# A change to a kernel

A Trainium2 kernel in raw Bass. Each change is traced through the code before it is run; then its result is given, and at the end why.

## The inputs

The reference program's inputs, by name, type and shape:

~~~text
L0_attn_hidden_states: float32 [2, 1024, 256]
L0_attn_Wqkv_w: float32 [4096, 256]
L0_attn_Wqkv_b: float32 [4096]
L0_attn_lambda_q1: float32 [128]
L0_attn_lambda_k1: float32 [128]
L0_attn_lambda_q2: float32 [128]
L0_attn_lambda_k2: float32 [128]
L0_attn_subln_w: float32 [256]
L0_attn_out_w: float32 [256, 2048]
L0_attn_out_b: float32 [256]
L0_ffn_W1: float32 [1024, 256]
L0_ffn_W2: float32 [256, 1024]
L0_ffn_W3: float32 [1024, 256]
L1_attn_Wq: float32 [256, 256]
L1_attn_bq: float32 [256]
L1_attn_Wk: float32 [256, 256]
L1_attn_bk: float32 [256]
L1_attn_Wv: float32 [256, 256]
L1_attn_bv: float32 [256]
L1_attn_Wo: float32 [256, 256]
L1_attn_bo: float32 [256]
L1_ffn_w12: float32 [8, 256, 256]
L1_ffn_w3: float32 [8, 256, 128]
L1_ffn_router_w: float32 [8, 256]
L1_ffn_expert_bias: float32 [8]
L1_ffn_sw1: float32 [1024, 256]
L1_ffn_sw2: float32 [1024, 256]
L1_ffn_sw3: float32 [256, 1024]
~~~

## The kernel

This version passes the check below. Parts that the changes do not touch are left out, as marked.

~~~python
from contextlib import ExitStack
import numpy as np
import concourse.bass as bass
from concourse import mybir
F32 = mybir.dt.float32
F32R = mybir.dt.float32r
BF16 = mybir.dt.bfloat16
ACT = mybir.ActivationFunctionType
ALU = mybir.AluOpType
AX = mybir.AxisListType
P = 128
B, T, HID = 2, 1024, 256
NT = T // P
KC = HID // P
HALF = 512
EPS = 1e-5
D0 = 128
GROUPS0 = 4
HEADS0 = 8
E0 = 2 * D0
LAMBDA_INIT = float(0.8 - 0.6 * np.exp(-0.3 * 1))
SCALE0 = float(D0 ** -0.5)
PROJ0 = 2 * D0 + 2 * 2 * D0 + E0
UNITS0 = 12
SPLIT_STEPS = (8, 9, 10, 11)
STEPS0 = 2 * NT
HEADS1, D1 = 16, 16
SLOT1 = 64
LOW_K1 = 48
# ... lines 30 to 35 stand in the diff
A_FREE = 1024
GROUPS_V, ROUNDS_V = 5, 2
MAX_ROW = 32
SCALE1 = float(D1 ** -0.5)
CH_F0, CH_SHARED, CH_ROUTED = 8, 8, 8
EXPERTS = 8
CHUNKS = CH_F0 + CH_SHARED + CH_ROUTED
QUAD = 4
FFN_COLS = 2 * KC * P + HID
def build(nc, d):
    with ExitStack() as ctx:
        program(nc, d, ctx)
def program(nc, d, ctx):
    def sem(name):
        return ctx.enter_context(nc.semaphore(name))
    def sb(name, shape, dt=F32, scope=ctx):
        return scope.enter_context(nc.sbuf_tensor(name, shape, dt))
    ps = [ctx.enter_context(nc.psum_tensor(f"ps{i}", [P, 2 * HALF], F32)) for i in range(4)]
    ring = [ps[0][:, 0:HALF], ps[0][:, HALF:], ps[1][:, 0:HALF], ps[1][:, HALF:]]
    xt_bank = [ps[2][:, 0:HALF], ps[2][:, HALF:], ps[3][:, 0:HALF], ps[3][:, HALF:]]
    X = sb("X", [P, NT, HID])
    XT_h = sb("XT_h", [P, KC, T], F32R)
    XT_l = sb("XT_l", [P, KC, T], F32R)
    ident = sb("ident", [P, P])
    ident_r = sb("ident_r", [P, P], F32R)
    mask_r = sb("mask_r", [P, P], F32R)
    rows_bc = sb("rows_bc", [P, 3, HID])
    subln = sb("subln", [P, KC])
    eps_col = sb("eps_col", [P, 1])
    bb = sb("bb", [P, 4])
    rbias = sb("rbias", [P, EXPERTS])
    first = sb("first", [P, EXPERTS])
    neglam = sb("neglam", [P, 1])
    Wa_raw = sb("Wa_raw", [P, KC, PROJ0])
    Wa_h = sb("Wa_h", [P, KC, PROJ0], F32R)
    Wa_l = sb("Wa_l", [P, KC, PROJ0], F32R)
    ba = sb("ba", [P, 6])
    bva = sb("bva", [P, E0])
    st = sb("st", [P, NT, 6])
    mv = sb("mv", [P, NT, 2])
    sd = sb("sd", [P, NT])
    rstd = sb("rstd", [P, NT])
# ... lines 78 to 89 left out
    with ExitStack() as s:
# ... lines 91 to 94 left out
        K_h = sb("K_h", [P, 2, T], F32R, s)
        K_l = sb("K_l", [P, 2, T], F32R, s)
        Q_h = sb("Q_h", [P, 2, 2, T], F32R, s)
        Q_l = sb("Q_l", [P, 2, 2, T], F32R, s)
        V_h = sb("V_h", [P, NT, E0], F32R, s)
        V_l = sb("V_l", [P, NT, E0], F32R, s)
        with ExitStack() as r:
            ones = sb("ones", [HEADS1, T], F32, r)
            zeros = sb("zeros", [2, T], F32, r)
        E1 = [sb(f"E1_{i}", [P, T], F32, s) for i in range(2)]
        E2 = [sb(f"E2_{i}", [P, T], F32, s) for i in range(2)]
        with ExitStack() as r:
            Xn = sb("Xn", [P, NT, HID], F32, r)
        PT_h = [sb(f"PT_h{i}", [P, T], F32R, s) for i in range(2)]
        PT_l = [sb(f"PT_l{i}", [P, T], F32R, s) for i in range(2)]
# ... lines 110 to 117 left out
        with ExitStack() as r:
            ramp = sb("ramp", [HEADS1, T], F32, r)
            ramp_hl = sb("ramp_hl", [HEADS1, 2, T], F32R, r)
# ... lines 121 to 125 left out
    causal = sb("causal", [P, HALF], BF16, s)
# ... lines 127 to 134 left out
    with ExitStack() as s:
        Fw_h = [sb(f"Fw_h{i}", [P, FFN_COLS], F32R, s) for i in range(QUAD)]
        Fw_l = [sb(f"Fw_l{i}", [P, FFN_COLS], F32R, s) for i in range(QUAD)]
        silu_g = [sb(f"silu_g{i}", [P, HALF], F32, s) for i in range(2)]
        Hf = [sb(f"Hf{i}", [P, T], F32, s) for i in range(2)]
        H_h = [sb(f"H_h{i}", [P, T], F32R, s) for i in range(2)]
        H_l = [sb(f"H_l{i}", [P, T], F32R, s) for i in range(2)]
# ... lines 142 to 149 left out
    with ExitStack() as s:
        QK_h = sb("QK_h", [P, 4, T], F32R, s)
        QK_l = sb("QK_l", [P, 4, T], F32R, s)
        PT = sb("PT", [P, PT_COLS], F32, s)
        QS = sb("QS", [P, 2 * Q_PAIRS, T], F32R, s)
        KS = sb("KS", [P, K_PAIRS, T], F32R, s)
# ... lines 156 to 163 left out
        masked = sb("masked", [P, RING1, HALF], F32, s)
        OTs = Wv_raw[:].rearrange("p a c n -> p (a c n)")[:, 0:HALF]
        O1T_h, O1T_l = QS[:, 0:KC], QS[:, KC:2 * KC]
# ... lines 167 to 229 left out
    y_taken = sem("y_taken")
    fw_hi = sem("fw_hi")
    fw_lo = sem("fw_lo")
    gate_mm = sem("gate_mm")
    up_mm = sem("up_mm")
    silu_done = sem("silu_done")
    gu_used = sem("gu_used")
    h_hi = sem("h_hi")
    h_lo = sem("h_lo")
    down_mm = sem("down_mm")
    rw_hi = sem("rw_hi")
    rw_lo = sem("rw_lo")
    lg_mm = sem("lg_mm")
    lg_copy = sem("lg_copy")
    lg_t = sem("lg_t")
    sig_exp = sem("sig_exp")
    rt_dve = sem("rt_dve")
    filled = sem("filled")
    wv_hi = sem("wv_hi")
    wv_lo = sem("wv_lo")
    v1_mm = sem("v1_mm")
    v1_done = sem("v1_done")
    vb_done = sem("vb_done")
    wb_hi = sem("wb_hi")
    wb_lo = sem("wb_lo")
    ramp_in = sem("ramp_in")
    rows_ready = sem("rows_ready")
    rows_out = sem("rows_out")
    u_mm = sem("u_mm")
    u_hi = sem("u_hi")
    u_lo = sem("u_lo")
    ks_in = [sem(f"ks_in{i}") for i in range(K_PAIRS)]
    qs_in = [sem(f"qs_in{i}") for i in range(Q_PAIRS)]
    a_ready = sem("a_ready")
    a_used = sem("a_used")
    nm_both = sem("nm_both")
    nm_hi = sem("nm_hi")
    nm_lo = sem("nm_lo")
    nt_ps = sem("nt_ps")
    n_done = sem("n_done")
    t_ready = sem("t_ready")
    t_used = sem("t_used")
    pv1_done = sem("pv1_done")
# ... lines 273 to 278 stand in the diff
    o1t_lo = sem("o1t_lo")
    y1_mm = sem("y1_mm")
    def pass3(pe, out, a_h, a_l, b_h, b_l, start, stop, **kw):
        nc.tensor.matmul(out, a_h, b_h, start=start, stop=False, **kw)
        nc.tensor.matmul(out, a_h, b_l, start=False, stop=False, **kw)
        return nc.tensor.matmul(out, a_l, b_h, start=False, stop=stop, **kw)
    def tile(i, n=P):
        return slice(i * n, (i + 1) * n)
    def key_span(i):
        w = (i + 1) * P
        return [(a, min(w, a + HALF)) for a in range(0, w, HALF)]
    def v_tiles(s):
        return (2 * s, 2 * s + 1) if s < 2 else (s + 2,) if s + 2 < NT else ()
    def out_bank(t, alone):
        return ps[2 if alone and t % 2 else 3][:, HALF:]
    def root_cols(a, half):
        return a.rearrange("p (h t) -> p h t", h=2)[:, :, tile(half, NT // 2)]
    def v_bank(t):
        return ps[3 - t % 2][:, HALF:HALF + E0]
    def tail0(last):
        u = [("u", i) for i in range(UNITS0)]
        if last:
            return [("t", STEPS0 - 2), ("v", STEPS0 - 3), ("t", STEPS0 - 1), ("v", STEPS0 - 2), ("r", 0), ("o", 0),
                    ("v", STEPS0 - 1)]
        return [("t", STEPS0 - 2), *u[0:2], ("v", STEPS0 - 3), *u[2:4], ("t", STEPS0 - 1), ("v", STEPS0 - 2), ("r", 0),
                *u[4:9], ("v", STEPS0 - 1), *u[9:10], ("r", 1), *u[10:]]
    def out0(s, late):
        t = 2 * (s - NT) + 1
        if s == NT - 1:
            return [] if late else [("t", 0)]
        if not NT <= s < NT + NT // 2:
            return []
        return [("t", i) for i in (t + late,) if i < NT] + [("y", t - 1 + late)]
    def bank1(i):
        return ps[i // 2][:, tile(i % 2, HALF)]
    def slot1(p):
        order = """a0 a1 t0 a2 a3 w4 a4 c0 a5 t1 a6 t2 a7 t3 a8 t4 a9 o0 t5 a10 v0 t6 m0 t7 a11 t8 a12
                   t9 a13 t10 a14 n0 a15 t11 t12 t13 a16 a17 v1 a18 t14 a19 t15 a20 t16 a21 t17 t18 a22
                   a23 t19 v2 t20 v3 t21 m1 t22 t23 n1""".split()
        tokens = [(x.rstrip("0123456789"), int(x.lstrip("abcdefghijklmnopqrstuvwxyz"))) for x in order]
        late = (("w", GROUPS_V - 1), ("c", 0), ("o", 0))
        if p == 0:
            return [t for t in tokens if t not in late]
        if p == PAIRS1 - 1:
            return [t for t in tokens if t[0] not in ("a", "m", "n")]
        return list(late) if p == PAIRS1 else tokens
# ... lines 325 to 340 left out
    def a_piece(j):
        n, k = (j // 4, j % 4) if j < 8 else (j % 2, 4 + (j - 8) // 2)
        i, a = (k, 0) if k < 4 else (4 + (k - 4) // 2, (k - 4) % 2 * HALF)
        return n, i, a, min((i + 1) * P, a + HALF)
    def t_piece(j):
        kb, n, half = (j // 4, j // 2 % 2, j % 2) if j < 16 else (4 + (j - 16) // 2, j % 2, 1)
        return n, kb, half, max(half * HALF, kb * P), (half + 1) * HALF
    T_INDEX = {t_piece(j)[:3]: j for j in range(PIECES1)}
    def v_round(r):
        found = []
        for c in range(4):
            todo = [(kb, n, q) for kb in range(NT) for n, q in ((0, c), (1, 3 - c)) if kb <= 2 * q + 1]
            found.append((c, *todo[r]))
        return found
    def v_group(k):
        return [m for r in range(k * ROUNDS_V, (k + 1) * ROUNDS_V) for m in v_round(r)]
    def v_last(p, j):
        n, kb, half = t_piece(j)[:3]
        return GROUPS_V * p + max(k for k in range(GROUPS_V) for c, b_, n_, q in v_group(k) if (b_, n_, q // 2) == (kb, n, half))
    PT_AT, PT_FREE = {}, {}
    owner, at = {}, 0
    for p in range(PAIRS1):
        for j in range(PIECES1):
            a, z = t_piece(j)[3:]
            at = at if at + z - a <= PT_COLS else 0
            blocks = range(at // P, (at + z - a) // P)
            PT_AT[p, j] = at
            PT_FREE[p, j] = max((v_last(*owner[i]) for i in blocks if i in owner), default=None)
            owner.update((i, (p, j)) for i in blocks)
            at += z - a
    LN_B = 4 * NT
    UNITS_IT = UNITS0 + NT
    R_B = 20
    STORES = 4
    TAKES = NT // 2 * (EXPERTS + 1)
    CONSTS = 8
    FILLS = 9
    block = ctx.enter_context(nc.Block())
    @block.sync
    def _(sp):
        def load_wa(g):
            sp.dma_start(Wa_raw[:], d["wa"][g]).then_inc(wa_in, 16)
# ... lines 383 to 414 stand in the diff
            sp.dma_start(Fw_raw[j % 2][:, 0:2 * KC * P], d["fa"][c]).then_inc(fw_in[j % 2], 16)
            sp.dma_start(Fw_raw[j % 2][:, 2 * KC * P:], down).then_inc(fw_in[j % 2], 16)
        def load_x(b):
            sp.dma_start(Xn[:], d["x"][b].rearrange("(t p) n -> p t n", p=P)).then_inc(x_in, 16)
        sp.dma_start(w2a[:], d["w2"]).then_inc(w2_in, 16)
        sp.dma_start(hada_raw[:], d["hada"]).then_inc(w2_in, 16)
        sp.dma_start(ramp[:], d["ramp"]).then_inc(ramp_in, 16)
        load_x(0)
        for t, src in ((ident, "ident"), (mask_raw, "mask"), (bb, "bb"), (subln, "subln")):
            sp.dma_start(t[:], d[src]).then_inc(const_in, 16)
        for t, src in ((rows_bc, "rows"), (lam_in, "lam"), (rbias, "rbias"), (first, "first")):
            sp.dma_start(t[:], d[src].partition_broadcast(P)).then_inc(const_in, 16)
        load_wa(0)
        load_ba(0)
        sp.wait_ge(w2_ready, 4)
        sp.dma_start(d["w2s"].rearrange("c p n -> p c n"), w2b[:]).then_inc(w2_out, 16)
        sp.wait_ge(rows_ready, 3)
        for r in range(2):
            sp.dma_start(d["krows"][:, r], ones[:]).then_inc(rows_out, 16)
        sp.dma_start(d["krows"][:, 2:4], ramp_hl[:].bitcast(F32)).then_inc(rows_out, 16)
        sp.dma_start(d["qrows"][0:2], zeros[:]).then_inc(rows_out, 16)
        sp.dma_start(d["qrows"][2:4], ones[0:2]).then_inc(rows_out, 16)
        sp.wait_ge(w2_out, 16)
        sp.wait_ge(rows_out, 80)
        with sp.Fori(0, B) as b:
            with sp.Fori(0, GROUPS0) as g:
                it = b * GROUPS0 + g
                sp.wait_ge(wa_lo, 4 * it + 4)
                load_wa(g + 1)
                sp.wait_ge(pj_dve, it * UNITS_IT + UNITS_IT)
                sp.nop(nofuse=True)
                sp.wait_ge(wo_lo, it + 1)
                sp.dma_start(Wo_raw[:], d["wo0"][g]).then_inc(wo_in, 16)
                load_ba(g + 1)
            with sp.Fori(0, CH_F0 // QUAD) as q:
                sp.wait_ge(pv_done, GROUPS0 * STEPS0 * (b + 1))
                for j in range(QUAD):
                    load_chunk(b, q * QUAD + j, j, d["w2s"][q * QUAD + j])
            sp.dma_start(Wv_raw[:], d["wvo"]).then_inc(wv_in, 16)
# ... lines 454 to 460 stand in the diff
            load_x(B - 1)
            for c in range(2, CH_SHARED):
                load_chunk(b, CH_F0 + c, c, d["fb"][c])
            with sp.Fori(0, CH_ROUTED // QUAD) as q:
                for j in range(QUAD):
                    e = q * QUAD + j
                    load_chunk(b, CH_F0 + CH_SHARED + e, j, d["fb"][CH_SHARED + e])
            for q in range(STORES):
                sp.wait_ge(ln_done, LN_B * b + LN_B - NT + (q + 1) * (NT // STORES))
                t = slice(q * (NT // STORES), (q + 1) * (NT // STORES))
                sp.dma_start(d["out"][b].rearrange("(t p) n -> p t n", p=P)[:, t], X[:, t]).then_inc(out_done, 16)
        sp.wait_ge(out_done, 16 * STORES * B + 1)
    @block.tensor
    def _(pe):
        def transpose_x(b, k, h):
            for j in (2 * h, 2 * h + 1):
                if k == 0:
                    pe.wait_ge(const_in, CONSTS * 16)
                    pe.wait_ge(x_in, 16 * b + 16)
                    pe.wait_ge(gu_used, 2 * CHUNKS * b + 2)
                else:
                    pe.wait_ge(ln_done, LN_B * b + NT * (k - 1) + 2 * j + 2)
                for c in range(KC):
                    for r in range(2):
                        mm = nc.tensor.transpose(xt_bank[j][:, c * 2 * P + r * P:c * 2 * P + (r + 1) * P],
                                                 (X if k else Xn)[:, 2 * j + r, tile(c)], ident[:])
                mm.then_inc(xt_ps, 1)
        def wait_xt(b, k, h=1):
            pe.wait_ge(xt_lo, LN_B // 2 * b + 4 * k + 2 * h + 2)
        def project0(it, u):
            if u == 0:
                pe.wait_ge(wa_lo, 4 * it + 4)
            if u < UNITS0:
                if u >= 4:
                    pe.wait_ge(pj_dve, UNITS_IT * it + u - 3)
                w, n = tile(u // 2), tile(u % 2, HALF)
                for c in range(KC):
                    mm = pass3(pe, ring[u % 4], Wa_h[:, c, w], Wa_l[:, c, w], XT_h[:, c, n], XT_l[:, c, n],
                               c == 0, c == KC - 1)
            else:
                t, w = u - UNITS0, slice(UNITS0 // 2 * P, PROJ0)
                if t >= 2:
# ... lines 503 to 507 left out
        def out_transpose(it, t, alone=False):
# ... lines 509 to 515 left out
        def out_product(it, t):
# ... lines 517 to 519 left out
            for c in range(4):
                mm = pass3(pe, ring[t % 2 * 2 + 1][:, 0:HID], OT_h[t % 2][:, c, :], OT_l[t % 2][:, c, :], Wo_h[:, c, :],
# ... lines 522 to 603 left out
        def gate_up(b, c, j, layer=None):
            cc = b * CHUNKS + c
            pe.wait_ge(fw_lo, cc + 3)
            for h in range(2):
# ... lines 608 to 611 left out
                for k, ready in ((0, gate_mm), (1, up_mm)):
                    for kc in range(KC):
                        w, n = tile(k * KC + kc), tile(h, HALF)
                        mm = pass3(pe, ps[2 + h][:, tile(k, HALF)], Fw_h[j][:, w], Fw_l[j][:, w],
                                   XT_h[:, kc, n], XT_l[:, kc, n], kc == 0, kc == KC - 1)
                    mm.then_inc(ready, 1)
        def down(b, c, j, expert=None):
            cc = b * CHUNKS + c
            w = slice(2 * KC * P, FFN_COLS)
            for t in range(NT):
                if t % 4 == 0:
                    pe.wait_ge(h_lo, 2 * cc + t // 4 + 5)
                if expert is not None and t % 2 == 0:
                    pe.wait_ge(y_taken, TAKES * b + NT // 2 * (expert + 1) + t // 2 + 1)
                mm = pass3(pe, ring[t // 2][:, tile(t % 2, HID)], H_h[j % 2][:, tile(t)], H_l[j % 2][:, tile(t)],
                           Fw_h[j][:, w], Fw_l[j][:, w], expert is not None, True, skip_group_check=True)
                if t in (1, 3, 5):
                    mm.then_inc(y_bank, 1)
            mm.then_inc(down_mm, 1)
        def ffn(b, layer, c0, shared, routed):
            def body(q, last, expert=None):
                for j in range(QUAD):
                    c = q * QUAD + (c0 + j)
                    if not (last and j == QUAD - 1):
                        gate_up(b, c + 1, (j + 1) % QUAD)
                    if j == 0 and expert is None:
                        pe.wait_ge(y_zero, 3 * b + 2 * layer + 1)
                    down(b, c, j, None if expert is None else expert + j)
            gate_up(b, c0, 0, layer)
            if routed:
                with pe.Fori(0, shared // QUAD) as q:
                    body(q, False)
                with pe.Fori(0, routed // QUAD - 1) as q:
                    body(q + shared // QUAD, False, q * QUAD)
                body(shared // QUAD + routed // QUAD - 1, True, routed - QUAD)
            else:
                quads(pe, shared // QUAD, body)
        def values1(b, t):
            if t == 0:
                pe.wait_ge(wv_lo, b + 1)
            if t % 4 >= 2:
                pe.wait_ge(v1_done, NT * b + t - 1)
            for c in range(KC):
                mm = pass3(pe, value1_bank(t), XT_h[:, c, tile(t)], XT_l[:, c, tile(t)], Wv_h[:, 0, c, :],
                           Wv_l[:, 0, c, :], c == 0, c == KC - 1)
            mm.then_inc(v1_mm, 1)
        def project1(b, n):
            if n == 0:
                pe.wait_ge(wb_lo, b + 1)
            if n % 4 >= 2:
                pe.wait_ge(u_lo, 8 * b + n - 1)
            r, h = unit1(n)
            w, x = tile(r // 2 + r % 2 * 2), tile(h, HALF)
            for c in range(KC):
                mm = pass3(pe, unit1_bank(n), Wb_h[:, c, w], Wb_l[:, c, w], XT_h[:, c, x], XT_l[:, c, x], c == 0, c == KC - 1)
# ... lines 667 to 676 stand in the diff
            mm = nc.tensor.matmul(bank1(j % RING1)[:, 0:z - a], QS[:, 2 * (p % Q_PAIRS) + n, tile(i)],
                                  KS[:, p % K_PAIRS, a:z], start=True, stop=True)
            mm.then_inc(a_ready, 1)
        def max_rows(b, p, half):
            G = PAIRS1 * b + p
            pe.wait_ge(nm_lo, 2 * G + half + 1)
            if half == 0 and p == 0:
                pe.wait_ge(v1_done, NT * b + NT)
            if half == 1:
                pe.wait_ge(n_done, 4 * G + 2)
            elif p >= 2:
                pe.wait_ge(o1_done, G - 1)
            for i in range(4):
                mm = nc.tensor.transpose(bank1(7)[:, tile(i)], nmax1_cols[:, 4 * half + i, :].bitcast(F32), ident[:])
            mm.then_inc(nt_ps, 1)
        def attn1_pair(b, p):
            G = PAIRS1 * b + p
            def score_piece_t(j):
                n, kb, half, a, z = t_piece(j)
                if j in (0, 1, 3):
                    pe.wait_ge(n_done, 4 * G + (1, 3, 3, 4)[j])
                if p == 0 and j < RING1:
                    pe.wait_ge(*((v1_done, NT * b + 4), (u_lo, 8 * b + 7), (u_lo, 8 * b + 8))[j])
                pe.wait_ge(t_used, PIECES1 * G + j + 1)
                bank, base = bank1(RING1 + j % RING1), z - HALF
                mm = nc.tensor.matmul(bank[:, a - base:], KS[:, p % K_PAIRS, tile(kb)], QS[:, 2 * (p % Q_PAIRS) + n, a:z],
                                      start=True, stop=True)
                if a == kb * P:
                    mm = nc.tensor.matmul(bank[:, a - base:a - base + P], mask_r[:], ident_r[:], start=False, stop=True,
                                          skip_group_check=True)
                mm.then_inc(t_ready, 1)
            def weigh_values(p, k):
                G = PAIRS1 * b + p
                last = max(T_INDEX[n, kb, q // 2] for c, kb, n, q in v_group(k))
                pe.wait_ge(t_used, PIECES1 * G + last + 1 + RING1)
                if k == 0:
                    pe.wait_ge(ots_done, G + 1)
                if k == 0 and p == 0:
                    pe.wait_ge(vb_done, NT * b + NT)
                for c, kb, n, q in v_group(k):
                    cut = P if kb == 2 * q + 1 else 0
                    j = T_INDEX[n, kb, q // 2]
                    at = PT_AT[p, j] + q * 2 * P - t_piece(j)[3]
                    mm = nc.tensor.matmul(bank1(6)[32 * c:32 * c + 32, n * 2 * P + cut:(n + 1) * 2 * P],
                                          Vs[:, kb, 2 * p + n, :], PT[:, at + cut:at + 2 * P], start=kb == 0 and n == 0, stop=True,
                                          skip_group_check=True, tile_position=(0, 32 * c))
                mm.then_inc(pv1_done, 1)
            def output(G):
                pe.wait_ge(ots_done, G + 2)
                if p < PAIRS1:
# ... lines 727 to 745 left out
        def attn1_out(b):
            pe.wait_ge(o1_done, PAIRS1 * b + PAIRS1)
# ... lines 748 to 753 left out
            for t in range(NT):
                pe.wait_ge(o1t_lo, 4 * b + t // 2 + 1)
                for c in range(KC):
                    mm = pass3(pe, ring[t // 2][:, tile(t % 2, HID)], O1T_h[:, c, tile(t)], O1T_l[:, c, tile(t)],
                               Wv_h[:, 1, c, :], Wv_l[:, 1, c, :], c == 0, c == KC - 1)
                mm.then_inc(y1_mm, 1)
        def router(b):
            pe.wait_ge(rw_lo, b + 1)
            for h in range(2):
                transpose_x(b, 3, h)
                wait_xt(b, 3, h)
                for c in range(KC):
                    n = tile(h, HALF)
# ... lines 767 to 782 left out
        with pe.Fori(0, B) as b:
# ... lines 784 to 808 left out
            for p in range(PAIRS1 + 1):
# ... lines 810 to 816 left out
    def _(act):
# ... lines 818 to 824 left out
        def split_wa(it, i):
            if i == 0:
                act.wait_ge(wa_in, 16 * it + 16)
                q = slice(2 * D0, UNITS0 // 2 * D0)
                nc.scalar.mul(Wa_raw[:, :, q], Wa_raw[:, :, q], SCALE0).then_inc(wa_scaled, 1)
                act.wait_ge(wa_scaled, it + 1)
            part = (slice(None), i // 2, tile(i % 2, PROJ0 // 2))
# ... lines 832 to 836 left out
        def take0(it, u):
            if u < UNITS0:
                act.wait_ge(pj_mm, UNITS_IT * it + u + 1)
                dst = K_h[:, u // 2, tile(u % 2, HALF)] if u < 4 else \
                    Q_h[:, (u - 4) // 4, (u - 4) // 2 % 2, tile(u % 2, HALF)]
                nc.scalar.activation(dst, ring[u % 4], ACT.Identity, bias=ba[:, u // 2:u // 2 + 1]).then_inc(pj_hi, 1)
        def out_root(it, half):
            act.wait_ge(or_var, 2 * it + half + 1)
            nc.scalar.activation(root_cols(orms[:, 1], half), root_cols(orms[:, 0], half), ACT.Sqrt).then_inc(or_act, 1)
        def out_high(it, t, alone=False):
# ... lines 847 to 894 left out
                elif kind == "o":
                    out_high(it, n, True)
                elif kind == "r":
                    if n == 1:
                        squares(STEPS0 - 1)
                    out_root(it, n)
                elif kind == "v":
                    if n == STEPS0 - 2:
                        if out:
                            act.wait_ge(y_mm, NT * it)
                        act.wait_ge(wo_scaled, KC * it + KC)
                        nc.scalar.copy(Wo_h[:], Wo_raw[:]).then_inc(wo_hi, 1)
                    squares(n - 1)
            if last:
                squares(STEPS0 - 1)
        def attn0_out(b):
            it = b * GROUPS0 + GROUPS0 - 1
            for t in range(1, NT):
                out_high(it, t, True)
                if t == 1:
                    out_root(it, 1)
                if t == NT // 2:
                    ffn_split(b, 0, 0)
        def ffn_split(b, c, j):
            cc = b * CHUNKS + c
            act.wait_ge(fw_in[j % 2], b * (CHUNKS * 16) + (c + (2 - j % 2)) * 16)
            nc.scalar.copy(Fw_h[j][:], Fw_raw[j % 2][:]).then_inc(fw_hi, 1)
        def ffn(b, c0, chunks):
            def body(q, last):
                for j in range(QUAD):
                    c = q * QUAD + (c0 + j)
                    cc = b * CHUNKS + c
                    if not (last and j == QUAD - 1):
                        ffn_split(b, c + 1, (j + 1) % QUAD)
                    act.wait_ge(down_mm, cc + 1)
                    for h in range(2):
                        act.wait_ge(gate_mm, 2 * cc + h + 1)
                        act.wait_ge(gu_used, 2 * cc + h + 1)
                        nc.scalar.activation(silu_g[h][:], ps[2 + h][:, 0:HALF], ACT.Silu).then_inc(silu_done, 1)
                        act.wait_ge(gu_used, 2 * cc + h + 3)
                        nc.scalar.copy(H_h[j % 2][:, tile(h, HALF)], Hf[j % 2][:, tile(h, HALF)]).then_inc(h_hi, 1)
            quads(act, chunks // QUAD, body)
# ... lines 937 to 952 stand in the diff
            nc.scalar.activation(QK_h[:, r, tile(h, HALF)], unit1_bank(n), ACT.Identity, bias=bb[:, r:r + 1]).then_inc(u_hi, 1)
        def max_rows(b, p, half):
            act.wait_ge(nt_ps, 2 * (PAIRS1 * b + p) + half + 1)
            for n in range(2):
                rows = slice(n * SLOT1 + MAX_ROW, n * SLOT1 + MAX_ROW + 2)
                nc.scalar.copy(QS[rows, 2 * (p % Q_PAIRS) + n, tile(half, HALF)], bank1(7)[rows]).then_inc(n_done, 1)
        def attn1_pair(b, p):
            G = PAIRS1 * b + p
            for kind, n in slot1(p):
                if kind == "t":
                    _, kb, half, a, z = t_piece(n)
                    at = a - (z - HALF)
                    if PT_FREE[p, n] is not None:
                        act.wait_ge(pv1_done, GROUPS_V * PAIRS1 * b + PT_FREE[p, n] + 1)
                    act.wait_ge(t_ready, PIECES1 * G + n + 1)
                    nc.scalar.activation(PT[:, PT_AT[p, n]:PT_AT[p, n] + z - a], bank1(RING1 + n % RING1)[:, at:], ACT.Exp,
                                         scale=SCALE1).then_inc(t_used, 1)
                elif kind == "n":
                    max_rows(b, p + 1, n)
                elif kind == "c":
                    act.wait_ge(pv1_done, GROUPS_V * G)
                    nc.scalar.copy(OTs, bank1(6)).then_inc(ots_done, 1)
        def attn1_out(b):
            for j in range(NT // 2):
                act.wait_ge(o1t_ps, 4 * b + j + 1)
                nc.scalar.copy(O1T_h[:, :, tile(j, 2 * P)],
                               xt_bank[j].rearrange("p (c n) -> p c n", c=KC)).then_inc(o1t_hi, 1)
        def router(b):
            act.wait_ge(lg_t, b + 1)
            nc.scalar.activation(ta[:], ps[1][:].rearrange("p (t n) -> p t n", t=NT)[:, :, 0:EXPERTS], ACT.Exp,
                                 scale=-1.0).then_inc(sig_exp, 1)
        for h in range(2):
            x_parts(0, 0, h)
        for i in range(4):
            split_wa(0, i)
        scale_ba(0)
        for q in range(4):
            act.wait_ge(pre_pe, q + 1)
            nc.scalar.mul(w2b[:, tile(q, 2), :], xt_bank[q].rearrange("p (c n) -> p c n", c=2),
                          float((CH_F0 * P) ** -0.5)).then_inc(w2_ready, 1)
        act.wait_ge(pre_dve, 13)
        nc.scalar.activation(lam_exp[:], lam_sum[:], ACT.Exp).then_inc(pre_act, 1)
        with act.Fori(0, B) as b:
            for u in range(UNITS0):
                take0(b * GROUPS0, u)
            attn0_group(b, 0, False, False)
            with act.Fori(1, GROUPS0 - 1) as g:
                attn0_group(b, g, True, False)
            attn0_group(b, GROUPS0 - 1, True, True)
            attn0_out(b)
            for h in range(2):
                ln_sqrt(b, 0, h)
                x_parts(b, 1, h)
            ffn(b, 0, CH_F0)
            act.wait_ge(wv_in, 16 * b + 16)
            nc.scalar.copy(Wv_h[:], Wv_raw[:]).then_inc(wv_hi, 1)
            split_wb(b)
            for h in range(2):
                ln_sqrt(b, 1, h)
            x_parts(b, 2, 0)
            for kind, n in FIRST1:
                if kind == "U":
# ... lines 1015 to 1022 stand in the diff
                elif kind == "n":
                    max_rows(b, 0, n)
            for p in range(PAIRS1 + 1):
                attn1_pair(b, p)
            act.wait_ge(rw_in, 16 * b + 16)
            nc.scalar.copy(Rw_h[:], Rw_raw[:]).then_inc(rw_hi, 1)
            attn1_out(b)
            ffn_split(b, CH_F0, 0)
            for h in range(2):
                ln_sqrt(b, 2, h)
                x_parts(b, 3, h)
            router(b)
            ffn(b, CH_F0, CH_SHARED + CH_ROUTED)
            for h in range(2):
                ln_sqrt(b, 3, h)
            for h in range(2):
                x_parts(b + 1, 0, h)
    @block.vector
    def _(dve):
        def x_parts(b, k, h):
            for j in (2 * h, 2 * h + 1):
                dve.wait_ge(xt_hi, LN_B // 2 * b + 4 * k + j + 1)
                n = tile(j, 2 * P)
                nc.vector.tensor_tensor(XT_l[:, :, n], xt_bank[j].rearrange("p (c n) -> p c n", c=KC),
                                        XT_h[:, :, n].bitcast(F32), ALU.subtract).then_inc(xt_lo, 1)
        def residual(b, k, t, y):
            return nc.vector.tensor_tensor(X[:, t, :], y, X[:, t, :], ALU.add)
        def stats(b, k, t):
            dve.wait_ge(z_done, LN_B * b + NT * k + t + 1)
            nc.vector.bn_stats(st[:, t, :], X[:, t, :]).then_inc(ln_st, 1)
        def moments(b, k, h):
            dve.wait_ge(ln_st, LN_B * b + NT * k + 4 * h + 4)
            dve.nop(nofuse=True)
            for t in range(4 * h, 4 * h + 4):
                nc.vector.bn_aggr(mv[:, t, :], st[:, t, :]).then_inc(ln_ag, 1)
        def layernorm(b, k, h):
            n = 8 * b + 2 * k + h + 1
            dve.wait_ge(ln_sd, n)
            nc.vector.reciprocal(rstd[:, tile(h, 4)], sd[:, tile(h, 4)]).then_inc(ln_rs, 1)
            dve.wait_ge(ln_rs, n)
            for t in range(4 * h, 4 * h + 4):
                nc.vector.tensor_scalar(X[:, t, :], X[:, t, :], mv[:, t, 0:1], rstd[:, t:t + 1], ALU.subtract,
# ... lines 1065 to 1080 left out
        def take0(it, u):
            h, l = (K_h, K_l) if u < 4 else (Q_h, Q_l)
            at = (slice(None), u // 2) if u < 4 else (slice(None), (u - 4) // 4, (u - 4) // 2 % 2)
            at += (tile(u % 2, HALF),)
            dve.wait_ge(pj_hi, UNITS0 * it + u + 1)
            nc.vector.scalar_tensor_tensor(out=l[at], in0=ring[u % 4], scalar=ba[:, u // 2:u // 2 + 1],
                                           in1=h[at].bitcast(F32), op0=ALU.add,
                                           op1=ALU.subtract).then_inc(pj_dve, 1)
        def out_mean(it, g, half):
            dve.wait_ge(sq_done, STEPS0 * it + (STEPS0 if half else STEPS0 - NT // 2) + 1)
            nc.vector.tensor_scalar(root_cols(orms[:, 0], half), root_cols(ssq[:, bass.ds(g % 2 * STEPS0, STEPS0)], half),
                                    1.0 / E0, EPS, ALU.mult, ALU.add).then_inc(or_var, 1)
        def out_rstd(it, half):
            dve.wait_ge(or_act, 2 * it + half + 1)
            nc.vector.reciprocal(root_cols(orstd[:], half), root_cols(orms[:, 1], half)).then_inc(or_done, 1)
            dve.wait_ge(or_done, 2 * it + half + 1)
# ... lines 1097 to 1103 left out
        def out_low(it, t, alone=False):
# ... lines 1105 to 1107 left out
        def attn0_group(b, g, out, last):
            it = b * GROUPS0 + g
            def project_out(s, late):
                for kind, t in out0(s, late) if out else ():
# ... lines 1112 to 1115 left out
                    else:
                        dve.wait_ge(y_mm, NT * (it - 1) + t + 1)
                        nc.vector.tensor_tensor(X[:, t, :], ring[t % 2 * 2 + 1][:, 0:HID], X[:, t, :],
# ... lines 1119 to 1174 left out
        def attn0_out(b):
# ... lines 1176 to 1184 left out
            add_norm(b, 0, next_tile, lambda t: residual(b, 0, t, ring[t % 2 * 2 + 1][:, 0:HID]))
# ... lines 1186 to 1188 left out
        def gated(b, c, j):
            cc = b * CHUNKS + c
            for h in range(2):
# ... lines 1192 to 1194 left out
                nc.vector.tensor_tensor(Hf[j % 2][:, tile(h, HALF)], ps[2 + h][:, HALF:], silu_g[h][:],
# ... lines 1196 to 1201 left out
        def out_tile(t):
            return ring[t // 2][:, tile(t % 2, HID)]
# ... lines 1204 to 1230 left out
        def project1(b, n):
            r, h = unit1(n)
            dve.wait_ge(u_hi, 8 * b + n + 1)
            nc.vector.scalar_tensor_tensor(out=QK_l[:, r, tile(h, HALF)], in0=unit1_bank(n), scalar=bb[:, r:r + 1],
                                           in1=QK_h[:, r, tile(h, HALF)].bitcast(F32), op0=ALU.add,
                                           op1=ALU.subtract).then_inc(u_lo, 1)
        def row_max(G, j):
            n, i, a, z = a_piece(j)
            dst = nmax1[:, i, n:n + 1] if i < 4 else nmax1_part[:, a // HALF, i - 4, n:n + 1]
            dve.wait_ge(a_ready, PIECES1 * G + j + 1)
            scores = bank1(j % RING1)[:, 0:z - a]
            if z == (i + 1) * P:
                dve.nop(nofuse=True)
                nc.vector.tensor_tensor_reduce(out=masked[:, j % RING1, 0:z - a], in0=scores, in1=causal[:, HALF - (z - a):],
# ... lines 1245 to 1248 left out
        def max_cols(G, h):
# ... lines 1250 to 1254 left out
            high, low = (nmax1_cols[:, tiles, MAX_ROW + i::SLOT1] for i in range(2))
# ... lines 1256 to 1258 left out
        def attn1_pair(b, p):
            G = PAIRS1 * b + p
            def output(G, p):
                turned = bank1(7).rearrange("p (k c e) -> p k c e", k=4, c=4)
                dve.wait_ge(o_ps, G + 1)
                nc.vector.reciprocal(rsum1[:], turned[:, :, :, D1]).then_inc(rs1_done, 1)
                dve.wait_ge(rs1_done, G + 1)
                for n in range(2):
                    dst = O1[:, :, tile(2 * p + n, D1)].rearrange("p (c k) e -> p k c e", k=2)
# ... lines 1268 to 1270 left out
                    ins = nc.vector.tensor_tensor(dst, turned[:, blocks, :, 0:D1],
                                                  rsum1[:, blocks].unsqueeze(3).to_broadcast([P, 2, 4, D1]), ALU.mult)
# ... lines 1273 to 1289 left out
        def router(b):
            for h in range(2):
                dve.wait_ge(lg_mm, 2 * b + h + 1)
                nc.vector.tensor_copy(LG[:, tile(h, HALF)], ps[0][:, tile(h, HALF)]).then_inc(lg_copy, 1)
            dve.wait_ge(sig_exp, b + 1)
            done = [0]
            def then(ins):
                done[0] += 1
                ins.then_inc(rt_dve, 1)
                dve.wait_ge(rt_dve, R_B * b + done[0])
# ... lines 1300 to 1303 left out
            def pick_first_best(vals, tmp, dst):
                then(nc.vector.tensor_reduce(tm[:], vals, AX.X, ALU.max))
                then(nc.vector.tensor_tensor(tmp, vals, over_e(tm), ALU.is_equal))
                then(nc.vector.tensor_tensor(tmp, tmp, over_t(first), ALU.mult))
# ... lines 1308 to 1322 left out
            assert done[0] == R_B
        dve.wait_ge(w2_in, 32)
        src, dst = w2a, w2b
        for n, h in enumerate((1, 2, 4)):
            v, o = (a[:].rearrange("p (g r h) n -> p g r (h n)", r=2, h=h) for a in (src, dst))
# ... lines 1328 to 1330 left out
            src, dst = dst, src
# ... lines 1332 to 1335 left out
        nc.vector.tensor_copy(w2_h[:], src[:]).then_inc(pre_hi, 1)
        dve.wait_ge(pre_hi, 1)
        nc.vector.tensor_tensor(w2_l[:], src[:], w2_h[:].bitcast(F32), ALU.subtract).then_inc(pre_dve, 1)
# ... lines 1339 to 1357 left out
        with dve.Fori(0, B) as b:
# ... lines 1359 to 1371 left out
            dve.wait_ge(filled, FILLS * b + FILLS)
            for kind, n in FIRST1:
# ... lines 1374 to 1377 left out
                elif kind == "a":
                    row_max(b * PAIRS1, n)
                elif kind == "m":
                    max_cols(b * PAIRS1, n)
            for p in range(PAIRS1 + 1):
# ... lines 1383 to 1393 left out
    def _(pool):
        def low(dst, full, high):
            return nc.gpsimd.tensor_tensor(dst, full, high.bitcast(F32), ALU.subtract)
        def split_wa(it, i):
            pool.wait_ge(wa_hi, 4 * it + i + 1)
            part = (slice(None), i // 2, tile(i % 2, PROJ0 // 2))
            low(Wa_l[part], Wa_raw[part], Wa_h[part]).then_inc(wa_lo, 1)
        def attn0_group(b, g, last):
            it = b * GROUPS0 + g
            for n in range(STEPS0):
# ... lines 1404 to 1406 left out
                pool.nop(nofuse=True)
# ... lines 1408 to 1418 left out
            pool.nop(nofuse=True)
# ... lines 1420 to 1430 left out
        def out_normalise(b, t):
            it, g = b * GROUPS0 + GROUPS0 - 1, GROUPS0 - 1
            if t % (NT // 2) == 0:
                pool.wait_ge(or_done, 2 * it + t // (NT // 2) + 1)
                pool.nop(nofuse=True)
            if t >= 2:
                pool.wait_ge(ot_ps, NT * it + t - 1)
                pool.nop(nofuse=True)
# ... lines 1439 to 1446 left out
        def add_bias(src, row):
            nc.gpsimd.tensor_tensor(X[:], src[:], rows_bc[:, row, :].unsqueeze(1).to_broadcast([P, NT, HID]),
                                    ALU.add).then_inc(xb_done, 1)
        def ffn(b, c0, chunks):
            def body(q, last):
                for j in range(QUAD):
# ... lines 1453 to 1455 left out
                    for h in range(2):
                        n = tile(h, HALF)
                        pool.wait_ge(h_hi, 2 * (b * CHUNKS + c) + h + 1)
                        low(H_l[j % 2][:, n], Hf[j % 2][:, n], H_h[j % 2][:, n]).then_inc(h_lo, 1)
                    if c0 == 0 and c < len(fills):
                        nc.gpsimd.memset(*fills[c]).then_inc(filled, 1)
            fills = [(nmax1_cols[:].bitcast(F32), 0.0), (Vs[:], 1.0)] + \
                [(a[:, tile(i, 2)].bitcast(F32), 0.0) for a, n in ((QS, 3), (KS, 2)) for i in range(n)]
# ... lines 1464 to 1479 left out
        with pool.Fori(0, B) as b:
# ... lines 1481 to 1489 left out
            nc.gpsimd.memset(causal[:, 0:HALF - P], 0.0).then_inc(filled, 1)
            nc.gpsimd.tensor_copy(causal[:, HALF - P:], mask_r[:].bitcast(F32)).then_inc(filled, 1)
# ... lines 1492 to 1494 left out
            for n in range(NT):
                pool.wait_ge(v1_done, NT * b + n + 1)
                values = Vs[:, n, :, 0:D1]
# ... lines 1498 to 1506 left out
def kernel(**inputs):
# ... lines 1508 to 1511 left out
    def rows(w):
        return w.T.reshape(-1, P, w.shape[0]).transpose(1, 0, 2)
# ... lines 1514 to 1516 left out
    for g in [*range(GROUPS0), 0]:
        k, v = slice(nq + g * E0, nq + (g + 1) * E0), slice(nq + nk + g * E0, nq + nk + (g + 1) * E0)
        q = slice(g * 2 * E0, (g + 1) * 2 * E0)
        wa.append(rows(np.concatenate([w[k], w[q], w[v]])))
        ba.append(np.concatenate([bias[k], bias[q]]).reshape(6, P).T)
# ... lines 1522 to 1526 left out
    ramp = -slopes[:, None] * (T - 1 - np.arange(T, dtype=f32))[None, :] / f32(SCALE1)
# ... lines 1528 to 1533 left out
    fb = np.concatenate([a["L1_ffn_sw3"].T.reshape(-1, P, HID), a["L1_ffn_w3"].transpose(0, 2, 1)])
# ... lines 1535 to 1539 left out
    arrays = {
# ... lines 1541 to 1543 left out
        "subln": a["L0_attn_subln_w"].reshape(KC, P).T,
# ... lines 1545 to 1553 left out
        "first": np.arange(EXPERTS, 0, -1).astype(f32),
# ... lines 1555 to 1558 left out
    d["out"] = nc.dram_tensor("out", (B, T, HID), F32, kind="ExternalOutput").ap()
    d["w2s"] = nc.dram_tensor("w2s", (CH_F0, P, HID), F32, kind="Internal").ap()
    d["krows"] = nc.dram_tensor("krows", (HEADS1, 4, T), F32, kind="Internal").ap()
    d["qrows"] = nc.dram_tensor("qrows", (4, T), F32, kind="Internal").ap()
# ... lines 1563 to 1565 left out
~~~

## The check

Each version is built for the chip and then run in the instruction-level simulator with its race detector on. The run must end, and the outputs must be finite and agree with the reference within bounds. A version can fail by a data race, a semaphore race, a deadlock, NaN or inf, wrong values, a read of memory that it has not written, or a refusal by the build. The simulator fills memory that was never written with NaN and refuses most reads of bytes that still belong to an earlier tile. The race detector takes semaphore waits and drains, with what follows from them, as order. Queue order serves between TensorE's matmuls and transposes, except in the row-tile case below; on another engine it does not order a compute instruction's write after an earlier compute instruction's read, whatever the distance. It also counts as data races, when nothing orders them, two engines on one PSUM bank and 32-partition quadrant, reads included; two matmuls from different row tiles of one tiling mode into one bank and quadrant; and two Pool instructions in which different Q7 cores both read or both write the same 16 partitions, the cores being counted from each operand's start partition. A wait on an engine's compute instruction covers its earlier compute instructions. Most reads of SBUF or PSUM bytes last written under another tensor's name are refused, padding included.

## Change 1, to the kernel above

~~~diff
--- before.py
+++ after.py
@@ -30,6 +30,7 @@
 PAIRS1 = HEADS1 // 2
 K_PAIRS, Q_PAIRS = 4, 3
 STACK_LOADS = 8
+FIRST_LOADS = 6
 PIECES1 = 24
 RING1 = 3
 PT_COLS = 12 * 512
@@ -273,6 +274,8 @@
     ots_done = sem("ots_done")
     o_ps = sem("o_ps")
     rs1_done = sem("rs1_done")
+    k_first = sem("k_first")
+    q_first = sem("q_first")
     o1_done = sem("o1_done")
     o1t_ps = sem("o1t_ps")
     o1t_hi = sem("o1t_hi")
@@ -383,32 +386,61 @@
         def load_ba(g):
             sp.dma_start(ba[:], d["ba"][g]).then_inc(ba_in, 16)
             sp.dma_start(bva[:], d["bva"][g].partition_broadcast(P)).then_inc(ba_in, 16)
-        def load_stack(b, p):
-            half, k_slot, q_slot = p // 4, p % K_PAIRS, p % Q_PAIRS
-            q, k = 2 * half, 2 * half + 1
+        def load_key_rows(b, p, cols, done):
+            half, slot = p // 4, p % K_PAIRS
+            for h in (2 * p, 2 * p + 1):
+                at, heads = h % 2 * SLOT1, slice(h % 8 * D1, h % 8 * D1 + D1)
+                for row, src in ((at, QK_h), (at + D1, QK_h), (at + LOW_K1, QK_l)):
+                    sp.dma_start(KS[row:row + D1, slot, cols].bitcast(F32),
+                                 src[heads, 2 * half + 1, cols].bitcast(F32)).then_inc(done, 16)
+        def load_key_ramps(p, done):
+            for h in (2 * p, 2 * p + 1):
+                at = h % 2 * SLOT1 + MAX_ROW
+                sp.dma_start(KS[at:at + 4, p % K_PAIRS].bitcast(F32), d["krows"][h]).then_inc(done, 16)
+        def load_keys(b, p):
             if p == 0:
                 sp.wait_ge(filled, FILLS * b + FILLS)
                 sp.nop(nofuse=True)
-            if p % 4 == 0:
-                sp.wait_ge(u_lo, 8 * b + 4 * half + 4)
-            ks = KS[:, k_slot].bitcast(F32)
             if p >= K_PAIRS:
                 sp.wait_ge(t_ready, PIECES1 * (PAIRS1 * b + p - K_PAIRS + 1))
+            load_key_ramps(p, ks_in[p % K_PAIRS] if p else k_first)
+            if p == 0:
+                load_query_ones(0, q_first)
+                for h in range(2):
+                    sp.wait_ge(u_lo, 8 * b + 2 * h + 2)
+                    load_key_rows(b, p, tile(h, HALF), ks_in[0] if h else k_first)
+                    load_query_rows(b, p, tile(h, HALF), qs_in[0] if h else q_first)
+                return
+            if p == 4:
+                sp.wait_ge(u_lo, 8 * b + 8)
+            load_key_rows(b, p, slice(0, T), ks_in[p % K_PAIRS])
+            load_queries(b, p)
+        def load_query_rows(b, p, cols, done):
+            half, slot = p // 4, p % Q_PAIRS
             for h in (2 * p, 2 * p + 1):
                 at, heads = h % 2 * SLOT1, slice(h % 8 * D1, h % 8 * D1 + D1)
-                for row, src in ((at, QK_h), (at + D1, QK_h), (at + LOW_K1, QK_l)):
-                    sp.dma_start(ks[row:row + D1], src[heads, k].bitcast(F32)).then_inc(ks_in[k_slot], 16)
-                sp.dma_start(ks[at + MAX_ROW:at + MAX_ROW + 4], d["krows"][h]).then_inc(ks_in[k_slot], 16)
-            if p == 0:
-                return
+                for row, src in ((at, QK_h), (at + D1, QK_l), (at + LOW_K1, QK_h)):
+                    sp.dma_start(QS[row:row + D1, 2 * slot + h % 2, cols].bitcast(F32),
+                                   src[heads, 2 * half, cols].bitcast(F32)).then_inc(done, 16)
+        def load_query_ones(p, done):
+            for h in range(2):
+                at = h * SLOT1 + MAX_ROW
+                sp.dma_start(QS[at:at + 4, 2 * (p % Q_PAIRS) + h].bitcast(F32), d["qrows"]).then_inc(done, 16)
+        def load_first_queries(b, h):
+            if h == 0:
+                load_query_ones(0, q_first)
+            sp.wait_ge(u_lo, 8 * b + 2 * h + 2)
+            sp.nop(nofuse=True)
+            load_query_rows(b, 0, tile(h, HALF), qs_in[0] if h else q_first)
+        def load_queries(b, p):
             if p >= Q_PAIRS:
                 sp.wait_ge(t_ready, PIECES1 * (PAIRS1 * b + p - Q_PAIRS + 1))
-            for h in (2 * p, 2 * p + 1):
-                at, heads = h % 2 * SLOT1, slice(h % 8 * D1, h % 8 * D1 + D1)
-                qs = QS[:, 2 * q_slot + h % 2].bitcast(F32)
-                for row, src in ((at, QK_h), (at + D1, QK_l), (at + LOW_K1, QK_h)):
-                    sp.dma_start(qs[row:row + D1], src[heads, q].bitcast(F32)).then_inc(qs_in[q_slot], 16)
-                sp.dma_start(qs[at + MAX_ROW:at + MAX_ROW + 4], d["qrows"]).then_inc(qs_in[q_slot], 16)
+                sp.nop(nofuse=True)
+            load_query_ones(p, qs_in[p % Q_PAIRS])
+            if p == 4:
+                sp.wait_ge(u_lo, 8 * b + 8)
+                sp.nop(nofuse=True)
+            load_query_rows(b, p, slice(0, T), qs_in[p % Q_PAIRS])
         def load_chunk(b, c, j, down):
             cc = b * CHUNKS + c
             sp.wait_ge(fw_lo, cc + 1)
@@ -454,7 +486,7 @@
             sp.dma_start(Rw_raw[:], d["rw"]).then_inc(rw_in, 16)
             sp.dma_start(Wb_raw[:], d["wb"]).then_inc(wb_in, 16)
             for p in range(PAIRS1):
-                load_stack(b, p)
+                load_keys(b, p)
             for c in range(2):
                 load_chunk(b, CH_F0 + c, c, d["fb"][c])
             sp.wait_ge(z_done, LN_B * b + 3 * NT)
@@ -667,10 +699,14 @@
             mm.then_inc(u_mm, 1)
         def score_piece(b, p, j):
             n, i, a, z = a_piece(j)
-            if j == 0:
-                pe.wait_ge(ks_in[p % K_PAIRS], 16 * STACK_LOADS * (PAIRS1 // K_PAIRS * b + p // K_PAIRS + 1))
-                uses = len(range(p % Q_PAIRS, PAIRS1, Q_PAIRS))
-                pe.wait_ge(qs_in[p % Q_PAIRS], 16 * STACK_LOADS * (uses * b + p // Q_PAIRS + 1))
+            if p == j == 0:
+                for done in (k_first, q_first):
+                    pe.wait_ge(done, 16 * STACK_LOADS * (b + 1))
+            if j == (0 if p else 8):
+                for ring, done in ((K_PAIRS, ks_in), (Q_PAIRS, qs_in)):
+                    first = FIRST_LOADS if p % ring == 0 else STACK_LOADS
+                    batch = first + STACK_LOADS * (len(range(p % ring, PAIRS1, ring)) - 1)
+                    pe.wait_ge(done[p % ring], 16 * (batch * b + first + STACK_LOADS * (p // ring)))
             if p == 0 and j == 2:
                 pe.wait_ge(v1_done, NT * b + 3)
             pe.wait_ge(a_used, PIECES1 * (PAIRS1 * b + p) + j + 1 - RING1 + A_FREE)
@@ -937,16 +973,6 @@
         def split_wb(it):
             act.wait_ge(wb_in, 16 * it + 16)
             nc.scalar.copy(Wb_h[:], Wb_raw[:]).then_inc(wb_hi, 1)
-        def load_first_queries(b):
-            act.wait_ge(filled, FILLS * b + FILLS)
-            act.nop(nofuse=True)
-            act.wait_ge(u_lo, 8 * b + 4)
-            for h in range(2):
-                at, heads = h * SLOT1, tile(h, D1)
-                qs = QS[:, h].bitcast(F32)
-                for row, src in ((at, QK_h), (at + D1, QK_l), (at + LOW_K1, QK_h)):
-                    act.dma_start(qs[row:row + D1], src[heads, 0].bitcast(F32)).then_inc(qs_in[0], 16)
-                act.dma_start(qs[at + MAX_ROW:at + MAX_ROW + 4], d["qrows"]).then_inc(qs_in[0], 16)
         def project1(b, n):
             r, h = unit1(n)
             act.wait_ge(u_mm, 8 * b + n + 1)
@@ -1015,8 +1041,6 @@
                     if n == 2:
                         x_parts(b, 2, 1)
                     project1(b, n)
-                    if n == 4:
-                        load_first_queries(b)
                 elif kind == "V":
                     act.wait_ge(v1_mm, NT * b + n + 1)
                     nc.scalar.copy(Vs[:, n, :, 0:D1], value1_bank(n).rearrange("p (h e) -> p h e", h=HEADS1)).then_inc(v1_done, 1)
~~~

### Trace

1. The hunks, in order.
 - A constant `FIRST_LOADS = 6`, and two semaphores `k_first` and `q_first`.
 - SP: `load_stack` becomes `load_keys`, `load_key_rows`, `load_key_ramps`, `load_query_rows`, `load_query_ones` and `load_queries`. They write KS and QS, read QK_h, QK_l, krows and qrows, and increment `ks_in`, `qs_in`, `k_first` and `q_first`. `load_first_queries` is also defined.
 - The SP call site is renamed to `load_keys(b, p)`.
 - PE `score_piece`: new waits at p=0, j=0 and at `j == (0 if p else 8)`.
 - ACT: its `load_first_queries` and the call after unit 4 are removed, and with them the waits on `filled` and on `u_lo` 8b+4.

2. Do the counts of `k_first` and `q_first` meet the wait? For p=0, `load_key_ramps(p, ks_in[p % K_PAIRS] if p else k_first)` issues 2 DMAs, and the h=0 `load_key_rows` issues 2 heads × 3 = 6. The total is 8 per batch. `load_query_ones(0, q_first)` gives 2 and the h=0 query rows give 6, again 8. The wait is `16 * STACK_LOADS * (b + 1)`: 128 at b=0 and 256 at b=1. It is the full total, so no partial sum can meet it.

3. `ks_in[0]`: p=0 adds 6 and p=4 adds 2+6=8, so a batch is 14. The formula gives first=6, batch=6+8·1=14, a wait of 16·6 at p=0, 16·14 at p=4, and 16·(14+6) at b=1, p=0. `ks_in[1]`: batch 16, waits of 8 and 16 loads. `qs_in[0]` serves p=0,3,6: 6+8+8=22, with waits at 6, 14 and 22. `qs_in[1]` serves p=1,4,7: 24. `qs_in[2]` serves p=2,5: 16. All agree. The p=4 increments follow SP's wait on `t_ready` ≥ 24(8b+1), which PE raises after its p=0 wait, so a later load cannot meet an earlier wait.

4. Does a piece with j<8 read only the first half? `a_piece(0)` is n=0, i=0, columns 0 to 128; `a_piece(7)` is n=1, i=3, columns 0 to 512. lhsT is `tile(i)` with i<4, below column 512. `a_piece(8)` is n=0, i=4, the first to touch queries 512 and up; it waits for `ks_in[0]` and `qs_in[0]`. The later DMAs write columns 512 to 1024 while PE reads 0 to 512, which are disjoint bytes. Ramp and ones rows (32 to 36 of each slot) cover all columns and are counted in the first semaphores.

5. Are the first-half sources written at `u_lo` 8b+2? `unit1` is left out. On ACT, `if n == 2: x_parts(b, 2, 1)` runs before unit 2, so units 0 and 1 can use only half 0 of XT, or PE and ACT would block each other. The passing code loaded pair 0 after `u_lo` 8b+4, from `QK_h` rows 0 and 1 over all T, so the first four units are r=0,1 by h=0,1. Units 0 and 1 are therefore r=0,1 at h=0. `u_lo` comes from DVE, which waited on `u_hi`, so both QK_h and QK_l are complete. For p=1 to 3, SP has passed 8b+4; p=4 waits for 8b+8. This closes.

6. Who orders the fills and old users of QS? `sp.wait_ge(filled, FILLS * b + FILLS)` with its nop stands first in p=0, ahead of ramps and ones, and SP issues everything else later. Slot reuse: `load_queries` at p≥3 waits for `t_ready` of pair p−3 before the ones; `load_keys` at p≥4 waits for pair p−4 before the ramps. The last t pieces wait on `n_done`, so ACT's writes of the max rows are covered too. For pair 0, ACT's copy into rows 32 and 33 follows nt_ps, the maxima and the a pieces, hence PE's `q_first` wait. The ones cannot land on top of it.

7. Can SP block? Pair 0 needs u_lo 2, then 4; pairs 1 and 2 need nothing more; pair 3's queries need t_ready of pair 0, whose inputs are issued already. Pair 3's scores come in slot 2, after pair 0's t pieces. At p=0, j=8 PE needs `u_lo` 4. The old ACT DMAs came after unit 4, so PE reaches unit 4 before a0, and no cycle forms.

8. Names and operands. `ring` in `score_piece` is a loop variable local to it, and the body uses `bank1`, not the PSUM list. The SP `load_first_queries` is never called. The DMAs are 16-row fp32 views, leading dimension on partitions, legal on SP.

9. What order left with the old waits? Previously a0 implied `u_lo` ≥ 8b+4; now only 8b+2. a0 and a1 write `bank1(0)` and `bank1(1)`. The t waits (`v1_done` 4, `u_lo` 7 and 8 for banks 3, 4, 5) and `j == 2` with `v1_done` 3 suggest units 0 to 3 in banks 0 and 1. Could DVE still read unit 2 or 3 there? `project1` waits `u_lo` 8b+n−1 for n=6 and 7, that is 5 and 6. If units 6 and 7 precede a0 on PE, the banks are free. `FIRST1` and `unit1_bank` are left out, and only unit 4 is shown to precede a0. `a_used` does not cover DVE's unit reads on the printed lines. This place stays open.

10. QK_h reuse across batches: every DMA that reads it is counted in a semaphore that PE waits for before the next batch's units, and ACT follows through `u_mm`. This closes.

11. Weighing: counts, halves, fills, reuse and progress close on printed lines. The riskiest new access is a0 or a1 writing a bank that units 2 and 3 may have used, closed by `pe.wait_ge(u_lo, 8 * b + n - 1)` at units 6 and 7 if these come first. The main fault to fear is a data race on that bank; no printed line establishes it, so the forecast is a pass with that reservation.

Verdict before the run: it passes the check (chance of passing: 62 in 100).

### Result

The version passed the check.

## Why change 1 passed

A near version failed with a semaphore race:

~~~text
SemaphoreRace: PE (I-15381) waits for semaphore $198 ks_in0 >= 128, which can be met by SP (I-220) (incremented it to 16), SP (I-221) (incremented it to 32), SP (I-229) (incremented it to 48), SP (I-230) (incremented it to 64), SP (I-231) (incremented it to 80), SP (I-232) (incremented it to 96), SP (I-233) (incremented it to 112), SP (I-234) (incremented it to 128) and also by SP (I-232) (incremented it to 96), SP (I-233) (incremented it to 112), SP (I-234) (incremented it to 128), SP (I-244) (incremented it to 144), SP (I-245) (incremented it to 160), SP (I-246) (incremented it to 176), SP (I-247) (incremented it to 192), SP (I-248) (incremented it to 208): on hardware the wait may pass af [cut]
~~~

From that version to this one (the hunks that bear on the fault; 3 others are left out):

~~~diff
--- before.py
+++ after.py
@@ -31,5 +31,5 @@
 K_PAIRS, Q_PAIRS = 4, 3
 STACK_LOADS = 8
-FIRST_LOADS = 2 + 6 + 6
+FIRST_LOADS = 6
 PIECES1 = 24
 RING1 = 3
@@ -275,4 +275,6 @@
     o_ps = sem("o_ps")
     rs1_done = sem("rs1_done")
+    k_first = sem("k_first")
+    q_first = sem("q_first")
     o1_done = sem("o1_done")
     o1t_ps = sem("o1t_ps")
@@ -385,5 +387,5 @@
             sp.dma_start(ba[:], d["ba"][g]).then_inc(ba_in, 16)
             sp.dma_start(bva[:], d["bva"][g].partition_broadcast(P)).then_inc(ba_in, 16)
-        def load_key_rows(b, p, cols):
+        def load_key_rows(b, p, cols, done):
             half, slot = p // 4, p % K_PAIRS
             for h in (2 * p, 2 * p + 1):
@@ -402,17 +404,17 @@
             if p >= K_PAIRS:
                 sp.wait_ge(t_ready, PIECES1 * (PAIRS1 * b + p - K_PAIRS + 1))
-            load_key_ramps(p)
+            load_key_ramps(p, ks_in[p % K_PAIRS] if p else k_first)
             if p == 0:
-                load_query_ones(0)
+                load_query_ones(0, q_first)
                 for h in range(2):
                     sp.wait_ge(u_lo, 8 * b + 2 * h + 2)
-                    load_key_rows(b, p, tile(h, HALF))
-                    load_query_rows(b, p, tile(h, HALF))
+                    load_key_rows(b, p, tile(h, HALF), ks_in[0] if h else k_first)
+                    load_query_rows(b, p, tile(h, HALF), qs_in[0] if h else q_first)
                 return
             if p == 4:
                 sp.wait_ge(u_lo, 8 * b + 8)
-            load_key_rows(b, p, slice(0, T))
+            load_key_rows(b, p, slice(0, T), ks_in[p % K_PAIRS])
             load_queries(b, p)
-        def load_query_rows(b, p, cols):
+        def load_query_rows(b, p, cols, done):
             half, slot = p // 4, p % Q_PAIRS
             for h in (2 * p, 2 * p + 1):
~~~

The change lets pair 0 start scoring on the first 512 columns while the second half is still loading. The easy way to break it is to let one semaphore count both halves.

The near version did that. There `ks_in[0]` collected ramps, first-half rows and second-half rows, and PE waited for a part of them: by the message 128, which is 16·8, or 8 of the 14 loads. The message lists increments up to 208 and says the wait can be met by two sets of increments, one of them including SP (I-244) to (I-248), which carry the count from 128 to 208. The two ramps and six first-half loads end at SP (I-234), so by the printed order these are second-half loads, issued while first-half loads may still be in flight. The Trainium skill's DMA page gives the reason: engines finish independently, and a later DMA's increments can fill an earlier one's count.

This version sends the first part elsewhere: `load_key_rows(b, p, tile(h, HALF), ks_in[0] if h else k_first)`, and likewise `q_first`. `k_first` receives 2 + 6 = 8 loads per batch and PE waits for `16 * STACK_LOADS * (b + 1)`, all of them. `ks_in[0]` then holds 6 at p=0 and 14 after p=4, again full totals, and p=4's loads follow SP's `t_ready` wait. Pieces below `j == 8` read only columns under 512, which the second-half DMAs do not write.

On a chip. No chip run of this version is shown, and a pass in the simulator leaves that open.

The trace in hindsight. The forecast was right. Step 2 decided it, with step 3: "It is the full total, so no partial sum can meet it", which is exactly what the near version lacked.

Two details are false, and neither changes the forecast. Step 6 says that the last t pieces wait on `n_done`; the code is `if j in (0, 1, 3)`, so early pieces wait, and the later ones follow them in PE's queue. Step 8 calls the DMAs 16-row views; those of the ramps and ones have 4 rows (`at:at+4`).

Recounted: 8 loads on `k_first` and on `q_first`; `ks_in[0]` 14 and `qs_in[0]` 22 per batch.

Step 9's doubt, a bank still read for units 2 or 3, is settled for the simulator by the pass. Steps 5 and 9 rested on `unit1`, `unit1_bank` and `FIRST1`, which are left out; step 5 inferred the unit order from the old wait.

To carry over. When one batch of DMAs is split so that a consumer may start on its first part, check that the early wait counts on a semaphore whose every other increment is already in the count or is ordered after the wait or after that part's increments, and that it asks for their full total.
